# A change to a kernel

A Trainium2 kernel in Tile. Each change is traced through the code before it is run; then its result is given, and at the end why.

## The inputs

From the reference program:

~~~python
kernel_name = 'mk_pixart_seq_d2_seqx_r4_a295e5'
~~~

The reference program's inputs, by name, type and shape:

~~~text
x: float32 [16, 256, 256]
cond_1024: float32 [16, 256]
ctx_1024: float32 [16, 256, 256]
L0_xcond_w_ada: float32 [256, 2304]
L0_xcond_b_ada: float32 [2304]
L0_xcond_w_qkv: float32 [256, 768]
L0_xcond_b_qkv: float32 [768]
L0_xcond_w_so: float32 [256, 256]
L0_xcond_b_so: float32 [256]
L0_xcond_w_q: float32 [256, 256]
L0_xcond_b_q: float32 [256]
L0_xcond_w_kv: float32 [256, 512]
L0_xcond_b_kv: float32 [512]
L0_xcond_w_co: float32 [256, 256]
L0_xcond_b_co: float32 [256]
L0_xcond_w_m1: float32 [256, 2048]
L0_xcond_b_m1: float32 [2048]
L0_xcond_w_m2: float32 [1024, 256]
L0_xcond_b_m2: float32 [256]
L1_xcond_Wq: float32 [256, 256]
L1_xcond_bq: float32 [256]
L1_xcond_Wkv: float32 [256, 512]
L1_xcond_bkv: float32 [512]
L1_xcond_Wp: float32 [256, 256]
L1_xcond_bp: float32 [256]
L1_xcond_Wss_q: float32 [256, 512]
L1_xcond_bss_q: float32 [512]
L1_xcond_Wss_kv: float32 [256, 512]
L1_xcond_bss_kv: float32 [512]
~~~

## The kernel

This version passes the check below. Parts that the changes do not touch are left out, as marked.

~~~python
from bisect import insort
from contextlib import ExitStack
from itertools import chain
import concourse.bass as bass
import concourse.tile as tile
from concourse import mybir
from concourse.bass import ds, ts
from concourse.masks import make_identity
from concourse._compat import with_exitstack
F32 = mybir.dt.float32
AF = mybir.ActivationFunctionType
ALU = mybir.AluOpType
AX = mybir.AxisListType
PSUM = bass.MemoryType.PSUM
P = 128
B, L, C = 16, 256, 256
NH, DH = 16, 16
WIN, SHIFT = 128, 64
HID = 1024
TOPK = 16
NCC = C // P
NT = L // P
NHC = HID // P
QSCALE = 0.25
EPS0, EPS1 = 1e-6, 1e-5
TAKEN = -(2.0 ** 126)
NW = 32
SWITCH, ISSUE = 0.1, 0.1
OWN = {"PE": 0.0, "DVE": 0.13, "ACT": 0.1, "POOL": 0.05, "SP": 0.0}
LAG = {"PE": 0.22, "DVE": 0.14, "ACT": 0.18, "POOL": 0.1, "SP": 0.2}
# ... lines 31 to 55 stand in the diff
                    continue
                same = [k for k in {*buf.writers, *buf.readers} if key is None or k is None or k == key]
                for k in same:
                    if k in buf.writers:
                        o.after.add(buf.writers[k])
                    if how == "w":
                        o.after.update(buf.readers.get(k, ()))
        for how, items in (("r", r), ("w", w)):
            for item in items:
                buf, key = item if isinstance(item, tuple) else (item, None)
                if how == "r":
                    buf.readers.setdefault(key, []).append(o)
                else:
                    if key is None:
                        buf.writers, buf.readers = {}, {}
                    buf.writers[key] = o
                    buf.readers[key] = []
        o.after.discard(o)
        for p in o.after:
            p.before.append(o)
        o.waits = len(o.after)
        self.ops.append(o)
        return o
    def order(self):
# ... lines 80 to 88 left out
        free = {e: 0.0 for e in ("PE", "DVE", "ACT", "POOL", "SP")}
        mode = None
        slots = {k: [(0.0, n) for n in range(len(v))] for k, v in self.tiles.items()}
        ready = {e: [] for e in free}
        for o in self.ops:
            if not o.waits:
                insort(ready[o.eng], (o.due, o.n, 0.0, o))
        done, open_users = [], {}
        while len(done) < len(self.ops):
            best = None
            for e, queue in ready.items():
# ... lines 100 to 124 left out
                first = min(f[0] for f in found)
                pick = min((f for f in found if f[0] <= first + NEAR), key=lambda f: f[1:3])
                if best is None or pick[0] < best[0]:
                    best = pick
            if best is None:
                raise RuntimeError(f"stuck after {len(done)} of {len(self.ops)} pieces: "
                                   f"{ {e: [(q[1], [b.kind for b in q[3].uses if b.slot is None]) for q in v[:5]] for e, v in ready.items()} }")
            start, _, n, at, o = best
# ... lines 133 to 139 stand in the diff
            for b in o.takes:
                b.slot = slots[b.kind].pop(0)[1]
                given[b.kind] += 1
                open_users[b] = len(b.users)
            for b in o.uses:
                open_users[b] -= 1
                if not open_users[b]:
                    insort(slots[b.kind], (max(u.end for u in b.users), b.slot))
# ... lines 148 to 154 stand in the diff
        return done
    def run(self):
        for o in self.order():
            for b in o.takes:
                b.t = self.tiles[b.kind][b.slot]
            o.emit()
@with_exitstack
def pixart_two_blocks(ctx: ExitStack, tc: tile.TileContext, i: dict, out: bass.AP):
# ... lines 163 to 309 stand in the diff
        "x": (5, [P, NT, C]), "cx": (3, [P, NT, C]), "st": (4, [P, NT, 6]), "mv": (4, [P, NT, 2]), "xn": (2, [P, NT, C]),
        "xT": (3, [P, NCC, L]), "q": (2, [P, NCC, L]), "q2": (2, [P, NCC, 2, L]),
        "k2": (4, [P, NCC, 2, L]), "v": (4, [P, NT, NH, NW]), "gate": (3, [P, 2, C]), "nm": (4, [P, P]), "nmT": (2, [P, L]),
        "top": (8, [P, 2, TOPK]), "ntop": (8, [P, 2]), "rest": (5, [P, 2, L]), "prT": (5, [P, 2, L]),
        "pTT": (5, [P, 4, P]), "pTO": (5, [P, 4, P]), "tr": (3, [P, 16, NW]), "rec": (3, [P, 16]), "on": (3, [P, 16, DH]),
        "oT": (2, [P, NCC, L]), "gated": (1, [P, NT, C]), "ma": (3, [P, L]), "mb": (3, [P, L]), "h": (12, [P, L]),
    }
    tiles = {k: [sb.tile(s, F32, name=f"{k}{n}") for n in range(c)] for k, (c, s) in shapes.items()}
    for kind, count in (("W", 8),):
        tiles[kind] = [ps.tile([P, 512], F32, name=f"{kind}{n}") for n in range(count)]
# ... lines 320 to 323 left out
    plan = Plan(tiles)
    op = plan.op
    def rolled(ap, b):
        return ((ap[b, SHIFT:SHIFT + P], slice(0, P), 0), (ap[b, SHIFT + P:L], slice(0, L - P - SHIFT), 1),
                (ap[b, 0:SHIFT], slice(P - SHIFT, P), 1))
    def heads_of(ap):
        return ap.rearrange("p (h d) -> p h d", d=DH)
    def load_x(b):
        x = Buf("x")
# ... lines 333 to 364 stand in the diff
            nc.gpsimd.tensor_tensor(m, m, neg_half, ALU.pow)
        op("POOL", 1.02, scales, r=[mv], w=[mv])
        for t in range(NT):
            op("POOL", 0.53, lambda t=t: nc.gpsimd.tensor_scalar(
                xn.t[:, t, :], x.t[:, t, :], mv.t[:, t, 0:1], mv.t[:, t, 1:2], ALU.subtract, ALU.mult),
               r=[x, mv], w=[(xn, t)])
        return xn
    def turned(x, also):
        w = Buf("W")
        def emit():
# ... lines 375 to 410 stand in the diff
        w = product(xT, wt, n0, [y])
        for m in range(NCC):
# ... lines 413 to 420 stand in the diff
    def values(xT, wt, n0):
        v, w = Buf("v"), Buf("W")
# ... lines 423 to 431 stand in the diff
    def probs_turned(pr, scale):
        w, pT = Buf("W"), Buf("pTT")
        def emit():
# ... lines 435 to 447 stand in the diff
            on.t[:, ds(first, n // NW), :], tr.t[:, :n // NW, 0:DH], rec.t[:, :n // NW].unsqueeze(2).to_broadcast([P, n // NW, DH]), ALU.mult),
           r=[tr, rec], w=[(on, first)])
    def turned_back(on, oT, m, q0, nq):
        op("DVE", 0.07 + nq * 0.00117, lambda: nc.vector.transpose(
            oT.t[:, m, ds(q0, nq)], on.t[:, :2 * nq // NW].rearrange("p (a q) d -> p q a d", a=2)), r=[on], w=[(oT, (m, q0))])
    def projected(oT, wt):
        pp = Buf("W")
# ... lines 455 to 462 stand in the diff
        def all_of_them():
            for piece in pieces:
                for j, s in zip(groups, banks):
                    emit(slice(32 * j, 32 * j + 32), s.t, *piece)
        made = op("PE", cost, all_of_them, r=r, w=banks, also=also, mode=32, after=after)
        return banks, made
    def weighted(pTs, v, m, pieces, cost):
        po = Buf("W")
        def emit():
            for a, kt, part, q0, nq, first, last in pieces:
                for j, pT in enumerate(pTs):
                    nc.tensor.matmul(po.t[ds(NW * j, NW), ds(q0, nq)], v.t[:, kt, 8 * m + 2 * j + a, :],
                                     pT.t.rearrange("p n q -> p (n q)")[:, ds(part, nq)], start=first, stop=last)
        op("PE", cost, emit, r=[*pTs, v], w=[po], mode=33)
        return po
    def maxima(banks, nm, groups, cols):
        for j, s in enumerate(banks):
            op("DVE", 0.61, lambda j=j, s=s: nc.vector.tensor_reduce(
                nm.t[:, ds(j, groups, step=4)], s.t.rearrange("p (g k) -> p g k", g=groups), AX.X, ALU.max, negate=True),
               r=[s], w=[(nm, j)])
    def lower(nms, q2, chunks):
        w, nmT = Buf("W"), Buf("nmT")
        rows = 8 * len(chunks)
        def emit():
            for t, nm in enumerate(nms):
                nc.tensor.transpose(w.t[:, ts(t, P)], nm.t, ident)
        op("PE", 0.28, emit, r=nms, w=[w], also=[nmT], mode=128)
        op("ACT", 0.32, lambda: nc.scalar.copy(nmT.t[:rows, :], w.t[:rows, :L]), r=[w], w=[nmT])
        def send():
# ... lines 492 to 504 stand in the diff
        v = values(xT, w_qkv, 2 * C)
        oT = Buf("oT")
        nms = [Buf("nm") for t in range(NT)]
        for t in range(NT):
# ... lines 509 to 515 stand in the diff
            on, pTs = Buf("on"), [Buf("pTO") for j in range(4)]
# ... lines 517 to 534 stand in the diff
        oT = Buf("oT")
        for m in range(NCC):
            for t in range(NT):
                pTs = []
                for jj in range(4 // TG):
                    due = b + (2 * m + t) / 4 + jj / (16 / TG)
                    plan.due = due - TG / 32
# ... lines 542 to 548 stand in the diff
                        plan.due = due + n / 32
                        found.append(topk_begun(s, top))
                    for n, f in enumerate(found):
# ... lines 552 to 575 stand in the diff
        op("ACT", 0.72, exps, r=[s, ntop], w=[pr])
        return top, rest, pr
    def topk_ended(top, rest, pr):
# ... lines 579 to 631 stand in the diff
            nms = [Buf("nm") for t in range(NT)]
# ... lines 633 to 639 stand in the diff
            on = Buf("on")
            for a in range(2):
# ... lines 642 to 650 stand in the diff
        op("DVE", 0.62, lambda: nc.vector.tensor_tensor(
            x.t.rearrange("p t c -> p (t c)"), x.t.rearrange("p t c -> p (t c)"), pp.t, ALU.add), r=[x, pp], w=[x])
# ... lines 653 to 659 stand in the diff
        total, gone = sum(o.cost for o in pieces), 0.0
# ... lines 661 to 675 stand in the diff
            topk_attention(xs[b], *ready.pop(b), b)
        first = len(plan.ops)
        if b + 1 < B:
            before(b + 1)
        stage(first, b + AHEAD[0], b + AHEAD[1])
        first = len(plan.ops)
        if b:
            plan.tag = ("mlp", b - 1)
# ... lines 684 to 694 left out
_OUTS = [((B, L, C), 'float32')]
def kernel(**inputs):
# ... lines 697 to 707 left out
    shape, dtype = _OUTS[0]
# ... lines 709 to 713 left out
~~~

## The check

Each version is built for the chip and then run in the instruction-level simulator with its race detector on. The run must end, and the outputs must be finite and agree with the reference within bounds. A version can fail by a data race, a semaphore race, a deadlock, NaN or inf, wrong values, a read of memory that it has not written, or a refusal by the build. The simulator fills memory that was never written with NaN and refuses most reads of bytes that still belong to an earlier tile. Tile gives a tile its slot at its first write; tiles of one tag take their slots in the order in which the code first writes them, while other ready work may be reordered; a deadlock over slots is found when the kernel is built.

## Change 1, to the kernel above

~~~diff
--- before.py
+++ after.py
@@ -31,25 +31,30 @@
 LOOK, NEAR, MODE_DUE = 100, 0.22, 0.1
 TG, KEEP = 4, 0.1
 AHEAD, AFTER = (-0.2, 0.61), (0.08, 1.33)
+LN_ACT = ()
+TH1 = 0
+GATE_ACT = ()
+ADD_ACT = 0
 LOOSE = ("W",)
 class Buf:
-    def __init__(self, kind):
-        self.kind, self.t, self.slot, self.rank = kind, None, None, None
+    def __init__(self, kind, t=None):
+        self.kind, self.t, self.slot, self.rank = kind, t, None, None
         self.writers, self.readers, self.users = {}, {}, []
 class Op:
-    __slots__ = ("tag", "eng", "cost", "emit", "due", "mode", "takes", "uses", "after", "before", "waits", "start", "end", "n")
+    __slots__ = ("tag", "eng", "cost", "hold", "own", "emit", "due", "mode", "takes", "uses", "after", "before", "waits", "start", "end", "n")
 class Plan:
     def __init__(self, tiles):
         self.tiles, self.ops, self.due, self.tag = tiles, [], 0.0, None
-    def op(self, eng, cost, emit, r=(), w=(), also=(), mode=None, after=()):
+    def op(self, eng, cost, emit, r=(), w=(), also=(), mode=None, after=(), hold=None, own=None):
         o = Op()
+        o.hold, o.own = cost if hold is None else hold, OWN[eng] if own is None else own
         o.eng, o.cost, o.emit, o.mode, o.n = eng, cost, emit, mode, len(self.ops)
         o.due, o.tag = self.due, self.tag
         o.after, o.before, o.takes, o.uses = {*after}, [], [], []
         for how, items in (("r", r), ("w", w), ("a", also)):
             for item in items:
                 buf, key = item if isinstance(item, tuple) else (item, None)
-                if o not in buf.users:
+                if buf.kind is not None and o not in buf.users:
                     buf.users.append(o)
                     o.uses.append(buf)
                 if how == "a":
@@ -133,7 +138,7 @@
             o.start = start
             ready[o.eng].remove((o.due, o.n, at, o))
             o.end = start + o.cost + LAG[o.eng]
-            free[o.eng] = start + (ISSUE if o.eng == "SP" else o.cost)
+            free[o.eng] = start + o.hold
             if o.eng == "PE":
                 mode = o.mode
             o.takes = [b for b in o.uses if b.slot is None]
@@ -148,7 +153,7 @@
             for s in o.before:
                 s.waits -= 1
                 if not s.waits:
-                    at = max(p.end - (LAG[p.eng] - OWN[p.eng] if p.eng == s.eng else 0.0) for p in s.after)
+                    at = max(p.end - (LAG[p.eng] - p.own if p.eng == s.eng else 0.0) for p in s.after)
                     insort(ready[s.eng], (s.due, s.n, at, s))
             done.append(o)
         self.span = max(free.values())
@@ -163,147 +168,21 @@
     nc = tc.nc
     const = ctx.enter_context(tc.tile_pool(name="const", bufs=1))
     dram = ctx.enter_context(tc.tile_pool(name="dram", bufs=1, space=bass.MemoryType.DRAM))
-    early = ExitStack()
-    ps_t = early.enter_context(tc.tile_pool(name="ps_t", bufs=2, space=PSUM))
-    ps_g = early.enter_context(tc.tile_pool(name="ps_g", bufs=2, space=PSUM))
+    def fixed(name, shape):
+        return Buf(None, const.tile(shape, F32, name=name))
     ident = const.tile([P, P], F32, name="ident")
     make_identity(nc, ident)
-    even = const.tile([P, 1], F32, name="even")
-    odd = const.tile([P, 1], F32, name="odd")
     neg_half = const.tile([P, NT], F32, name="neg_half")
     nc.gpsimd.memset(neg_half, -0.5)
+    masks = const.tile([P, 2], F32, name="masks")
+    qmasks = const.tile([P, 2], F32, name="qmasks")
+    ones = const.tile([P, 2], F32, name="ones")
     by_head = ident.rearrange("p (g two d) -> p g two d", two=2, d=DH)
-    nc.vector.tensor_reduce(even, by_head[:, :, 0, :], AX.XY, ALU.add)
-    nc.vector.tensor_reduce(odd, by_head[:, :, 1, :], AX.XY, ALU.add)
-    col_of, rows = {}, 0
-    with tc.tile_pool(name="bias_rows", bufs=1) as brp:
-        names = ["L0_xcond_b_ada", "L0_xcond_b_qkv", "L0_xcond_b_q", "L0_xcond_b_kv", "L0_xcond_b_m1",
-                 "L1_xcond_bq", "L1_xcond_bkv", "L1_xcond_bss_q", "L1_xcond_bss_kv"]
-        total = sum(i[n].shape[0] // P for n in names)
-        brows = brp.tile([total, P], F32, name="brows")
-        for n in names:
-            k = i[n].shape[0] // P
-            nc.sync.dma_start(brows[rows:rows + k, :], i[n].rearrange("(r p) -> r p", p=P))
-            col_of[n] = rows
-            rows += k
-        pb = ps_t.tile([P, 512], F32, tag="t", name="pb")
-        nc.tensor.transpose(pb[:, :total], brows, ident[:total, :total])
-        bcol = const.tile([P, total], F32, name="bcol")
-        nc.vector.tensor_copy(bcol, pb[:, :total])
-    def col(name, chunk):
-        c = col_of[name] + chunk
-        return bcol[:, c:c + 1]
-    masks = const.tile([P, 2], F32, name="masks")
-    nc.vector.tensor_copy(masks[:, 0:1], even)
-    nc.vector.tensor_copy(masks[:, 1:2], odd)
-    qmasks = const.tile([P, 2], F32, name="qmasks")
-    nc.vector.tensor_scalar(qmasks, masks, QSCALE, None, ALU.mult)
-    ones = const.tile([P, 2], F32, name="ones")
     by_pair = ident.rearrange("p (g c) -> p g c", c=2 * DH)
     for par in range(2):
+        nc.vector.tensor_reduce(masks[:, par:par + 1], by_head[:, :, par, :], AX.XY, ALU.add)
         nc.vector.tensor_reduce(ones[:, par:par + 1], by_pair[:, :, DH * (1 - par):DH * (1 - par) + 1], AX.XY, ALU.add)
-    qbias, kbias = {}, {}
-    for kind, qn, kn, k0 in (("self", "L0_xcond_b_qkv", "L0_xcond_b_qkv", 2), ("topk", "L0_xcond_b_q", "L0_xcond_b_kv", 0),
-                             ("last", "L1_xcond_bq", "L1_xcond_bkv", 0)):
-        qb = const.tile([P, 2, NCC], F32, name=f"qb_{kind}")
-        kb = const.tile([P, 2, NCC], F32, name=f"kb_{kind}")
-        for par in range(2):
-            nc.vector.tensor_scalar(qb[:, par, :], bcol[:, ds(col_of[qn], NCC)],
-                                    QSCALE if kind == "topk" else qmasks[:, par:par + 1], None, ALU.mult)
-            nc.vector.tensor_scalar(kb[:, par, :], bcol[:, ds(col_of[kn] + k0, NCC)], masks[:, par:par + 1],
-                                    0.0 if kind == "topk" else ones[:, par:par + 1], ALU.mult, ALU.add)
-        qbias[kind], kbias[kind] = qb, kb
-    half = const.tile([P, 2 * NHC], F32, name="half")
-    nc.vector.tensor_scalar(half, bcol[:, ds(col_of["L0_xcond_b_m1"], 2 * NHC)], 0.5, None, ALU.mult)
-    def weight(name, eng):
-        w = i[name]
-        k, n = w.shape
-        t = const.tile([P, k // P, n], F32, name=f"w_{name}")
-        eng.dma_start(t, w.rearrange("(c p) n -> p c n", p=P))
-        return t
-    last_row = const.tile([P, C], F32, name="last_row")
-    ada_shift = const.tile([P, 3, NCC, B], F32, name="ada_shift")
-    ada_scale = const.tile([P, 3, NCC, B], F32, name="ada_scale")
-    ss_scale = {s: const.tile([P, NCC, B], F32, name=f"ss_scale_{s}") for s in ("q", "kv")}
-    ss_bias = {s: const.tile([P, NCC, B], F32, name=f"ss_bias_{s}") for s in ("q", "kv")}
-    gates_dram = dram.tile([B, 3, 2, C], F32, name="gates_dram")
-    with tc.tile_pool(name="cond", bufs=1) as cp:
-        cond = cp.tile([B, C], F32, name="cond")
-        nc.scalar.dma_start(cond, i["cond_1024"])
-        w_ada = cp.tile([P, NCC, 9 * C], F32, name="w_ada")
-        for c in range(NCC):
-            (nc.sync, nc.scalar)[c].dma_start(w_ada[:, c, :], i["L0_xcond_w_ada"][c * P:(c + 1) * P, :])
-        w_qkv = weight("L0_xcond_w_qkv", nc.sync)
-        w_so = weight("L0_xcond_w_so", nc.sync)
-        w_co = weight("L0_xcond_w_co", nc.sync)
-        w1_p = weight("L1_xcond_Wp", nc.sync)
-        w_ss = {}
-        for s, n in (("q", "L1_xcond_Wss_q"), ("kv", "L1_xcond_Wss_kv")):
-            w_ss[s] = cp.tile([P, NCC, 2 * C], F32, name=f"w_ss_{s}")
-            nc.gpsimd.dma_start(w_ss[s], i[n].rearrange("(c p) n -> p c n", p=P))
-        nc.gpsimd.dma_start(last_row, i["L1_xcond_bp"].partition_broadcast(P))
-        b_gate = cp.tile([B, 3, C], F32, name="b_gate")
-        b_proj = cp.tile([B, 3, C], F32, name="b_proj")
-        for g, n in enumerate(("L0_xcond_b_so", "L0_xcond_b_co", "L0_xcond_b_m2")):
-            off = (3 * g + 2) * C
-            nc.gpsimd.dma_start(b_gate[:, g, :], i["L0_xcond_b_ada"][off:off + C].partition_broadcast(B))
-            nc.gpsimd.dma_start(b_proj[:, g, :], i[n].partition_broadcast(B))
-        scond = cp.tile([B, C], F32, name="scond")
-        nc.scalar.activation(scond, cond, AF.Tanh, scale=0.5)
-        nc.vector.scalar_tensor_tensor(scond, scond, 1.0, cond, ALU.add, ALU.mult)
-        nc.vector.tensor_scalar(scond, scond, 0.5, None, ALU.mult)
-        pc = ps_t.tile([P, 512], F32, tag="t", name="pc")
-        for c in range(NCC):
-            nc.tensor.transpose(pc[:, ts(c, B)], scond[:, ts(c, P)], ident[:B, :B])
-        condT = cp.tile([P, NCC, B], F32, name="condT")
-        nc.vector.tensor_copy(condT.rearrange("p c b -> p (c b)"), pc[:, :NCC * B])
-        def columns(dst, w, first, bias0, plus_one):
-            pm = ps_g.tile([P, 512], F32, tag="g", name="pm")
-            for m in range(NCC):
-                for c in range(NCC):
-                    nc.tensor.matmul(pm[:, ts(m, B)], w[:, c, ds((first + m) * P, P)], condT[:, c, :],
-                                     start=c == 0, stop=c == NCC - 1)
-            for m in range(NCC):
-                b = bcol[:, bias0 + first + m:bias0 + first + m + 1]
-                if plus_one:
-                    nc.vector.tensor_scalar(dst[:, m, :], pm[:, ts(m, B)], b, 1.0, ALU.add, ALU.add)
-                else:
-                    nc.vector.tensor_scalar(dst[:, m, :], pm[:, ts(m, B)], b, None, ALU.add)
-        for g in range(3):
-            columns(ada_shift[:, g], w_ada, 6 * g, col_of["L0_xcond_b_ada"], False)
-            columns(ada_scale[:, g], w_ada, 6 * g + 2, col_of["L0_xcond_b_ada"], True)
-        for s in ("q", "kv"):
-            columns(ss_scale[s], w_ss[s], 0, col_of[f"L1_xcond_bss_{s}"], True)
-            columns(ss_bias[s], w_ss[s], 2, col_of[f"L1_xcond_bss_{s}"], False)
-        value_bias = {}
-        for kind, n, k0, w in (("self", "L0_xcond_b_qkv", 4, w_so), ("topk", "L0_xcond_b_kv", 2, w_co),
-                               ("last", "L1_xcond_bkv", 2, w1_p)):
-            bv = cp.tile([P, NCC, P], F32, name=f"bv_{kind}")
-            nc.vector.tensor_copy(bv, bcol[:, ds(col_of[n] + k0, NCC)].unsqueeze(2).to_broadcast([P, NCC, P]))
-            pv = ps_g.tile([P, 512], F32, tag="g", name="pv")
-            for c in range(NCC):
-                nc.tensor.matmul(pv[:, :C], bv[:, c, :], w[:, c, :], start=c == 0, stop=c == NCC - 1)
-            if kind == "last":
-                nc.vector.tensor_tensor(last_row, pv[:, :C], last_row, ALU.add)
-            else:
-                g = ("self", "topk").index(kind)
-                nc.vector.tensor_tensor(b_proj[:, g, :], pv[:B, :C], b_proj[:, g, :], ALU.add)
-        grow = cp.tile([B, 3, 2, C], F32, name="grow")
-        for g in range(3):
-            pg = ps_g.tile([P, 512], F32, tag="g", name="pg")
-            for c in range(NCC):
-                nc.tensor.matmul(pg[:B, :C], condT[:, c, :], w_ada[:, c, ds((3 * g + 2) * C, C)],
-                                 start=c == 0, stop=c == NCC - 1)
-            nc.vector.tensor_tensor(grow[:, g, 0, :], pg[:B, :C], b_gate[:, g, :], ALU.add)
-            nc.vector.tensor_tensor(grow[:, g, 1, :], grow[:, g, 0, :], b_proj[:, g, :], ALU.mult)
-        nc.sync.dma_start(gates_dram, grow)
-    w_kv = weight("L0_xcond_w_kv", nc.sync)
-    w_q = weight("L0_xcond_w_q", nc.sync)
-    w_m1 = weight("L0_xcond_w_m1", nc.sync)
-    w_m2 = weight("L0_xcond_w_m2", nc.sync)
-    w1_q = weight("L1_xcond_Wq", nc.sync)
-    w1_kv = weight("L1_xcond_Wkv", nc.sync)
-    early.close()
+    nc.vector.tensor_scalar(qmasks, masks, QSCALE, None, ALU.mult)
     sb = ctx.enter_context(tc.tile_pool(name="sb", bufs=1))
     ps = ctx.enter_context(tc.tile_pool(name="ps", bufs=1, space=PSUM))
     shapes = {
@@ -333,32 +212,44 @@
         def emit():
             for src, parts, t in rolled(i["x"], b):
                 nc.sync.dma_start(x.t[parts, t, :], src)
-        op("SP", 3.0, emit, w=[x])
+        op("SP", 3.0, emit, w=[x], hold=1.5)
         return x
     def load_cx(b):
         cx = Buf("cx")
-        op("SP", 3.0, lambda: nc.sync.dma_start(cx.t, i["ctx_1024"][b].rearrange("(t p) c -> p t c", p=P)), w=[cx])
+        op("SP", 3.0, lambda: nc.sync.dma_start(cx.t, i["ctx_1024"][b].rearrange("(t p) c -> p t c", p=P)), w=[cx], hold=0.7)
         return cx
     def gate(x, b, g):
         row = Buf("gate")
-        op("SP", 3.0, lambda: nc.sync.dma_start(row.t, gates_dram[b, g].partition_broadcast(P)), w=[row])
+        op("SP", 3.0, lambda: nc.sync.dma_start(row.t, gates[g].t[b].partition_broadcast(P)),
+           r=[gates[g]], w=[row], hold=0.5)
         op("POOL", 1.3, lambda: nc.gpsimd.tensor_tensor(
             x.t, x.t, row.t[:, 1, :].unsqueeze(1).to_broadcast([P, NT, C]), ALU.add), r=[x, row], w=[x])
         return row
-    def add_gated(x, pp, row):
+    def add_gated(x, pp, row, name):
         gated = Buf("gated")
-        op("DVE", 0.62, lambda: nc.vector.tensor_tensor(
+        if name in GATE_ACT:
+            op("ACT", 0.48, lambda: nc.scalar.copy(gated.t.rearrange("p t c -> p (t c)"), pp.t), r=[pp], w=[gated])
+            op("POOL", 1.25, lambda: nc.gpsimd.tensor_tensor(gated.t, gated.t, row.t[:, 0, :].unsqueeze(1).to_broadcast([P, NT, C]), ALU.mult), r=[gated, row], w=[gated])
+        else:
+          op("DVE", 0.62, lambda: nc.vector.tensor_tensor(
             gated.t, pp.t.rearrange("p (t c) -> p t c", t=NT), row.t[:, 0, :].unsqueeze(1).to_broadcast([P, NT, C]),
             ALU.mult), r=[pp, row], w=[gated])
         op("POOL", 1.25, lambda: nc.gpsimd.tensor_tensor(x.t, x.t, gated.t, ALU.add), r=[x, gated], w=[x])
-    def normalized(x, eps):
+    def normalized(x, eps, name):
         st, mv, xn = Buf("st"), Buf("mv"), Buf("xn")
         def stats():
             for t in range(NT):
                 nc.vector.bn_stats(st.t[:, t, :], x.t[:, t, :])
             for t in range(NT):
                 nc.vector.bn_aggr(mv.t[:, t, 0:2], st.t[:, t, :])
-        op("DVE", 0.9, stats, r=[x], w=[st, mv])
+        if name in LN_ACT:
+            for t in range(NT):
+                op("ACT", 0.5, lambda t=t: nc.scalar.activation(xn.t[:, t, :], x.t[:, t, :], AF.Identity, accum_out=mv.t[:, t, 0:1]), r=[x], w=[(mv, t), (xn, t)])
+            op("POOL", 0.35, lambda: nc.gpsimd.tensor_scalar(mv.t[:, :, 0], mv.t[:, :, 0], -1 / C, None, ALU.mult), r=[mv], w=[mv])
+            for t in range(NT):
+                op("ACT", 0.6, lambda t=t: nc.scalar.activation(xn.t[:, t, :], x.t[:, t, :], AF.Square, bias=mv.t[:, t, 0:1], accum_out=mv.t[:, t, 1:2]), r=[x, (mv, t)], w=[(mv, t), (xn, t)])
+        else:
+            op("DVE", 0.9, stats, r=[x], w=[st, mv])
         def scales():
             m = mv.t[:, :, 1]
             nc.gpsimd.tensor_scalar(m, m, eps, None, ALU.add)
@@ -375,36 +266,36 @@
             for c in range(NCC):
                 for t in range(NT):
                     nc.tensor.transpose(w.t[:, ds(c * L + t * P, P)], x.t[:, t, ts(c, P)], ident)
-        op("PE", 0.5, emit, r=[x], w=[w], also=also, mode=128)
+        op("PE", 0.47, emit, r=[x], w=[w], also=also, mode=128)
         return w
-    def channel_major(x, scale=None, bias=None, b=0):
+    def channel_major(x, g=None, b=0):
         xT = Buf("xT")
         w = turned(x, [xT])
-        if scale is None:
+        if g is None:
             op("ACT", 0.5, lambda: nc.scalar.copy(xT.t.rearrange("p c l -> p (c l)"), w.t), r=[w], w=[xT])
             return xT
         def emit():
             for c in range(NCC):
                 nc.scalar.activation(xT.t[:, c, :], w.t[:, ts(c, L)], AF.Identity,
-                                     bias=bias[:, c, b:b + 1], scale=scale[:, c, b:b + 1])
-        op("ACT", 0.92, emit, r=[w], w=[xT])
+                                     bias=ada["shift", g].t[:, c, b:b + 1], scale=ada["scale", g].t[:, c, b:b + 1])
+        op("ACT", 0.92, emit, r=[w, ada["shift", g], ada["scale", g]], w=[xT])
         return xT
     def product(xT, wt, n0, also):
         w = Buf("W")
         def emit():
             for m in range(2):
                 for c in range(NCC):
-                    nc.tensor.matmul(w.t[:, ts(m, L)], wt[:, c, ds(n0 + m * P, P)], xT.t[:, c, :],
+                    nc.tensor.matmul(w.t[:, ts(m, L)], wt.t[:, c, ds(n0 + m * P, P)], xT.t[:, c, :],
                                      start=c == 0, stop=c == NCC - 1)
-        op("PE", 1.73, emit, r=[xT], w=[w], also=also, mode=128)
+        op("PE", 1.73, emit, r=[xT, wt], w=[w], also=also, mode=128)
         return w
     def queries(xT, wt, kind):
         q = Buf("q")
         w = product(xT, wt, 0, [q])
         def emit():
             for m in range(NCC):
-                nc.scalar.activation(q.t[:, m, :], w.t[:, ts(m, L)], AF.Identity, bias=qbias[kind][:, 0, m:m + 1], scale=QSCALE)
-        op("ACT", 0.73, emit, r=[w], w=[q])
+                nc.scalar.activation(q.t[:, m, :], w.t[:, ts(m, L)], AF.Identity, bias=qbias[kind].t[:, 0, m:m + 1], scale=QSCALE)
+        op("ACT", 0.73, emit, r=[w, qbias[kind]], w=[q])
         return q
     def by_parity(xT, wt, n0, kind, buf, scale, bias):
         y = Buf(buf)
@@ -413,8 +304,8 @@
             def emit(m=m):
                 for par in range(2):
                     nc.scalar.activation(y.t[:, m, par, :], w.t[:, ts(m, L)], AF.Identity,
-                                         bias=bias[kind][:, par, m:m + 1], scale=scale[:, par:par + 1])
-            op("ACT", 0.9, emit, r=[w], w=[(y, m)])
+                                         bias=bias[kind].t[:, par, m:m + 1], scale=scale[:, par:par + 1])
+            op("ACT", 0.9, emit, r=[w, bias[kind]], w=[(y, m)])
         return y
     def keys(xT, wt, n0, kind):
         return by_parity(xT, wt, n0, kind, "k2", masks, kbias)
@@ -423,9 +314,9 @@
         def emit():
             for t in range(NT):
                 for c in range(NCC):
-                    nc.tensor.matmul(w.t[:, ts(t, C)], xT.t[:, c, ts(t, P)], wt[:, c, ds(n0, C)],
+                    nc.tensor.matmul(w.t[:, ts(t, C)], xT.t[:, c, ts(t, P)], wt.t[:, c, ds(n0, C)],
                                      start=c == 0, stop=c == NCC - 1)
-        op("PE", 1.73, emit, r=[xT], w=[w], also=[v], mode=128)
+        op("PE", 1.73, emit, r=[xT, wt], w=[w], also=[v], mode=128)
         op("ACT", 0.5, lambda: nc.scalar.copy(v.t[:, :, :, 0:DH], w.t.rearrange("p (t h d) -> p t h d", t=NT, d=DH)),
            r=[w], w=[v])
         return v
@@ -435,13 +326,13 @@
             flat = pr.t.rearrange("p a k -> p (a k)")
             for n in range(4):
                 nc.tensor.transpose(w.t[:, ts(n, P)], flat[:, ts(n, P)], ident)
-        op("PE", 0.5, emit, r=[pr], w=[w], also=[pT], mode=128)
+        op("PE", 0.47, emit, r=[pr], w=[w], also=[pT], mode=128)
         flat = lambda: pT.t.rearrange("p n q -> p (n q)")
         op("ACT", 0.5, lambda: nc.scalar.activation(flat(), w.t, AF.Copy, scale=scale), r=[w], w=[pT])
         return pT
     def divided(po, on, first, n):
         tr, rec = Buf("tr"), Buf("rec")
-        op("DVE", 0.07 + n * 0.00133, lambda: nc.vector.transpose(
+        op("DVE", 0.13 + n * 0.0012, lambda: nc.vector.transpose(
             tr.t[:, :n // NW].rearrange("p q d -> p (q d)"), po.t[:, :n]), r=[po], w=[tr])
         op("DVE", 0.16, lambda: nc.vector.reciprocal(rec.t[:, :n // NW], tr.t[:, :n // NW, DH]), r=[tr], w=[rec])
         op("POOL", 0.06 + n * 0.0013, lambda: nc.gpsimd.tensor_tensor(
@@ -455,8 +346,8 @@
         def emit():
             for t in range(NT):
                 for c in range(NCC):
-                    nc.tensor.matmul(pp.t[:, ts(t, C)], oT.t[:, c, ts(t, P)], wt[:, c, :], start=c == 0, stop=c == NCC - 1)
-        op("PE", 1.73, emit, r=[oT], w=[pp], mode=128)
+                    nc.tensor.matmul(pp.t[:, ts(t, C)], oT.t[:, c, ts(t, P)], wt.t[:, c, :], start=c == 0, stop=c == NCC - 1)
+        op("PE", 1.73, emit, r=[oT, wt], w=[pp], mode=128)
         return pp
     def four(pieces, emit, cost, r, also=(), after=(), groups=range(4)):
         banks = [Buf("W") for j in groups]
@@ -492,13 +383,129 @@
             for n, m in enumerate(chunks):
                 for a in range(2):
                     nc.sync.dma_start(q2.t[DH * (1 - a)::NW, m, a, :], nmT.t[ds(8 * n + 4 * a, 4), :])
-        op("SP", 2.2, send, r=[nmT], w=[(q2, m) for m in chunks])
+        op("SP", 2.2, send, r=[nmT], w=[(q2, m) for m in chunks], hold=0.4 * len(chunks) * 2)
     def exponentials(banks, pTs):
         for s, pT in zip(banks, pTs):
             op("ACT", 0.5, lambda s=s, pT=pT: nc.scalar.activation(pT.t.rearrange("p n q -> p (n q)"), s.t, AF.Exp),
                r=[s], w=[pT])
+    bias_names = ["L0_xcond_b_qkv", "L0_xcond_b_ada", "L0_xcond_b_q", "L0_xcond_b_kv", "L0_xcond_b_m1",
+                  "L1_xcond_bq", "L1_xcond_bkv", "L1_xcond_bss_q", "L1_xcond_bss_kv"]
+    col_of, total = {}, 0
+    for n in bias_names:
+        col_of[n] = total
+        total += i[n].shape[0] // P
+    bcol = fixed("bcol", [P, total])
+    half = fixed("half", [P, 2 * NHC])
+    qbias = {k: fixed(f"qb_{k}", [P, 2, NCC]) for k in ("self", "topk", "last")}
+    kbias = {k: fixed(f"kb_{k}", [P, 2, NCC]) for k in ("self", "topk", "last")}
+    weights = {n: fixed(f"w_{n}", [P, i[n].shape[0] // P, i[n].shape[1]]) for n in (
+        "L0_xcond_w_qkv", "L0_xcond_w_so", "L0_xcond_w_q", "L0_xcond_w_kv", "L0_xcond_w_co", "L0_xcond_w_m1", "L0_xcond_w_m2",
+        "L1_xcond_Wq", "L1_xcond_Wkv", "L1_xcond_Wp")}
+    w_qkv, w_so, w_q, w_kv, w_co, w_m1, w_m2, w1_q, w1_kv, w1_p = weights.values()
+    ada = {(how, g): fixed(f"ada_{how}_{g}", [P, NCC, B]) for how in ("shift", "scale") for g in (0, 1, 2, "q", "kv")}
+    condT = fixed("condT", [P, NCC, B])
+    last_row = fixed("last_row", [P, C])
+    gates = [Buf(None, dram.tile([B, 2, C], F32, name=f"gates_{g}")) for g in range(3)]
+    def col(name, chunk):
+        c = col_of[name] + chunk
+        return bcol.t[:, c:c + 1]
+    def load_weight(n):
+        buf, k = weights[n], i[n].shape[0] * i[n].shape[1] / 256
+        op("SP", 2.0 + 0.0026 * k, lambda: nc.sync.dma_start(buf.t, i[n].rearrange("(c p) n -> p c n", p=P)), w=[buf],
+           hold=max(0.5, 0.0026 * k))
+    def biases_loaded():
+        rows = Buf("h")
+        def emit():
+            for n in bias_names:
+                k = i[n].shape[0] // P
+                nc.sync.dma_start(rows.t[col_of[n]:col_of[n] + k, :P], i[n].rearrange("(r p) -> r p", p=P))
+        op("SP", 4.7, emit, w=[rows], hold=2.7)
+        return rows
+    def biases(rows):
+        w = Buf("W")
+        op("PE", 0.2, lambda: nc.tensor.transpose(w.t[:, :total], rows.t[:total, :P], ident[:total, :total]), r=[rows], w=[w], mode=128)
+        op("DVE", 0.2, lambda: nc.vector.tensor_copy(bcol.t, w.t[:, :total]), r=[w], w=[bcol])
+    def attention_biases(kind, qn, kn, k0):
+        def emit():
+            for par in range(2):
+                nc.vector.tensor_scalar(qbias[kind].t[:, par, :], bcol.t[:, ds(col_of[qn], NCC)],
+                                        QSCALE if kind == "topk" else qmasks[:, par:par + 1], None, ALU.mult)
+                nc.vector.tensor_scalar(kbias[kind].t[:, par, :], bcol.t[:, ds(col_of[kn] + k0, NCC)], masks[:, par:par + 1],
+                                        0.0 if kind == "topk" else ones[:, par:par + 1], ALU.mult, ALU.add)
+        op("DVE", 0.65, emit, r=[bcol], w=[qbias[kind], kbias[kind]])
+    def conditioned():
+        y, sy, w = Buf("h"), Buf("h"), Buf("W")
+        op("SP", 2.0, lambda: nc.sync.dma_start(y.t[:B, :], i["cond_1024"]), w=[y], hold=0.4)
+        op("ACT", 1.7, lambda: nc.scalar.activation(sy.t[:B, :], y.t[:B, :], AF.Tanh, scale=0.5), r=[y], w=[sy])
+        def silu():
+            nc.vector.scalar_tensor_tensor(sy.t[:B, :], sy.t[:B, :], 1.0, y.t[:B, :], ALU.add, ALU.mult)
+            nc.vector.tensor_scalar(sy.t[:B, :], sy.t[:B, :], 0.5, None, ALU.mult)
+        op("DVE", 0.8, silu, r=[y, sy], w=[sy])
+        def emit():
+            for c in range(NCC):
+                nc.tensor.transpose(w.t[:, ts(c, B)], sy.t[:B, ts(c, P)], ident[:B, :B])
+        op("PE", 0.3, emit, r=[sy], w=[w], mode=128)
+        op("DVE", 0.2, lambda: nc.vector.tensor_copy(condT.t.rearrange("p c b -> p (c b)"), w.t[:, :NCC * B]), r=[w], w=[condT])
+    def ada_piece(src):
+        w = Buf("rest")
+        op("SP", 2.7, lambda: nc.sync.dma_start(w.t, src.rearrange("(c p) n -> p c n", p=P)), w=[w], hold=0.7)
+        return w
+    def ada_columns(dst, src, bias, chunk, plus_one):
+        w, pm = ada_piece(src), Buf("W")
+        def emit():
+            for m in range(NCC):
+                for c in range(NCC):
+                    nc.tensor.matmul(pm.t[:, ts(m, B)], w.t[:, c, ts(m, P)], condT.t[:, c, :], start=c == 0, stop=c == NCC - 1)
+        op("PE", 1.7, emit, r=[w, condT], w=[pm], mode=128)
+        def out_of_it():
+            for m in range(NCC):
+                if plus_one:
+                    nc.vector.tensor_scalar(dst.t[:, m, :], pm.t[:, ts(m, B)], col(bias, chunk + m), 1.0, ALU.add, ALU.add)
+                else:
+                    nc.vector.tensor_scalar(dst.t[:, m, :], pm.t[:, ts(m, B)], col(bias, chunk + m), None, ALU.add)
+        op("DVE", 0.32, out_of_it, r=[pm, bcol], w=[dst])
+    def value_bias(n, k0, w):
+        bv, pv = Buf("h"), Buf("W")
+        rep = lambda: bv.t.rearrange("p (c q) -> p c q", c=NCC)
+        op("DVE", 0.35, lambda: nc.vector.tensor_copy(
+            rep(), bcol.t[:, ds(col_of[n] + k0, NCC)].unsqueeze(2).to_broadcast([P, NCC, P])), r=[bcol], w=[bv])
+        def emit():
+            for c in range(NCC):
+                nc.tensor.matmul(pv.t[:, :C], rep()[:, c, :], w.t[:, c, :], start=c == 0, stop=c == NCC - 1)
+        op("PE", 0.86, emit, r=[bv, w], w=[pv], mode=128)
+        return pv
+    def gate_rows(g, proj, value=None):
+        rows = Buf("gate")
+        off = (3 * g + 2) * C
+        def emit():
+            nc.sync.dma_start(rows.t[:B, 0, :], i["L0_xcond_b_ada"][off:off + C].partition_broadcast(B))
+            nc.sync.dma_start(rows.t[:B, 1, :], i[proj].partition_broadcast(B))
+        op("SP", 3.0, emit, w=[rows], hold=1.0)
+        w, pg = ada_piece(i["L0_xcond_w_ada"][:, off:off + C]), Buf("W")
+        if value:
+            pv = value_bias(*value)
+            op("DVE", 0.34, lambda: nc.vector.tensor_tensor(rows.t[:B, 1, :], pv.t[:B, :C], rows.t[:B, 1, :], ALU.add), r=[pv, rows], w=[rows])
+        def product():
+            for c in range(NCC):
+                nc.tensor.matmul(pg.t[:B, :C], condT.t[:, c, :], w.t[:, c, :], start=c == 0, stop=c == NCC - 1)
+        op("PE", 0.86, product, r=[w, condT], w=[pg], mode=128)
+        def both():
+            nc.vector.tensor_tensor(rows.t[:B, 0, :], pg.t[:B, :C], rows.t[:B, 0, :], ALU.add)
+            nc.vector.tensor_tensor(rows.t[:B, 1, :], rows.t[:B, 0, :], rows.t[:B, 1, :], ALU.mult)
+        op("DVE", 0.75, both, r=[pg, rows], w=[rows])
+        op("SP", 2.5, lambda: nc.sync.dma_start(gates[g].t, rows.t[:B]), r=[rows], w=[gates[g]], hold=0.5)
+    def ada_of(g):
+        for how, n in (("shift", 3 * g), ("scale", 3 * g + 1)):
+            ada_columns(ada[how, g], i["L0_xcond_w_ada"][:, n * C:(n + 1) * C], "L0_xcond_b_ada", n * NCC, how == "scale")
+    def ss_of(s):
+        for how, n in (("scale", 0), ("shift", 1)):
+            ada_columns(ada[how, s], i[f"L1_xcond_Wss_{s}"][:, n * C:(n + 1) * C], f"L1_xcond_bss_{s}", n * NCC, how == "scale")
+    def last_bias():
+        op("SP", 2.5, lambda: nc.sync.dma_start(last_row.t, i["L1_xcond_bp"].partition_broadcast(P)), w=[last_row], hold=0.5)
+        pv = value_bias("L1_xcond_bkv", 2, w1_p)
+        op("DVE", 0.34, lambda: nc.vector.tensor_tensor(last_row.t, pv.t[:, :C], last_row.t, ALU.add), r=[pv, last_row], w=[last_row])
     def self_attention(x, b):
-        xT = channel_major(normalized(x, EPS0), ada_scale[:, 0], ada_shift[:, 0], b)
+        xT = channel_major(normalized(x, EPS0, "self"), 0, b)
         row = gate(x, b, 0)
         q2 = by_parity(xT, w_qkv, 0, "self", "q2", qmasks, qbias)
         k2 = keys(xT, w_qkv, C, "self")
@@ -509,7 +516,7 @@
             banks, _ = four([(2 * m + a, m, a) for m in range(NCC) for a in range(2)],
                             lambda rows, s, n, m, a, t=t: nc.tensor.matmul(
                                 s[:, ts(n, P)], q2.t[rows, m, a, ts(t, P)], k2.t[rows, m, a, ts(t, P)], start=True, stop=True),
-                            0.95, [q2, k2], [nms[t]])
+                            0.88, [q2, k2], [nms[t]])
             maxima(banks, nms[t], 4, 4)
         lower(nms, q2, range(NCC))
         for m in range(NCC):
@@ -517,18 +524,18 @@
             banks, _ = four([(2 * a + t, a, t) for a in range(2) for t in range(NT)],
                             lambda rows, s, n, a, t, m=m: nc.tensor.matmul(
                                 s[:, ts(n, P)], k2.t[rows, m, a, ts(t, P)], q2.t[rows, m, a, ts(t, P)], start=True, stop=True),
-                            0.95, [(q2, m), (k2, m)], pTs)
+                            0.88, [(q2, m), (k2, m)], pTs)
             exponentials(banks, pTs)
             po = weighted(pTs, v, m, [(a, t, (2 * a + t) * P, (2 * a + t) * P, P, True, True)
-                                      for a in range(2) for t in range(NT)], 0.5)
+                                      for a in range(2) for t in range(NT)], 0.88)
             divided(po, on, 0, 512)
             turned_back(on, oT, m, 0, L)
-        add_gated(x, projected(oT, w_so), row)
+        add_gated(x, projected(oT, w_so), row, "self")
     def topk_prepared(x, cx, b):
         cT = channel_major(cx)
         k2 = keys(cT, w_kv, 0, "topk")
         v = values(cT, w_kv, C)
-        xT = channel_major(normalized(x, EPS0), ada_scale[:, 1], ada_shift[:, 1], b)
+        xT = channel_major(normalized(x, EPS0, "topk"), 1, b)
         row = gate(x, b, 1)
         return queries(xT, w_q, "topk"), k2, v, row
     def topk_attention(x, q, k2, v, row, b):
@@ -542,7 +549,7 @@
                     tops = [Buf("top") for j in range(TG)]
                     banks, made = four([()], lambda rows, s, t=t, m=m: nc.tensor.matmul(
                         s, q.t[rows, m, ts(t, P)], k2.t[rows, m, :, :], start=True, stop=True),
-                        1.06, [q, k2], tops, [last_of["topk"]] if "topk" in last_of else [], range(TG * jj, TG * jj + TG))
+                        0.88, [q, k2], tops, [last_of["topk"]] if "topk" in last_of else [], range(TG * jj, TG * jj + TG))
                     last_of["topk"] = made
                     found = []
                     for n, (s, top) in enumerate(zip(banks, tops)):
@@ -552,24 +559,24 @@
                         plan.due = due + (n + TG) / 32
                         pTs.append(topk_ended(*f))
                 po = weighted(pTs, v, m, [(a, kt, (2 * a + kt) * P, a * P, P, kt == 0, kt == NT - 1)
-                                          for a in range(2) for kt in range(NT)], 0.5)
+                                          for a in range(2) for kt in range(NT)], 0.88)
                 on = Buf("on")
                 divided(po, on, 0, 256)
                 turned_back(on, oT, m, t * P, P)
-        add_gated(x, projected(oT, w_co), row)
+        add_gated(x, projected(oT, w_co), row, "topk")
     last_of = {}
     def topk_begun(s, top):
         ntop, rest, pr = Buf("ntop"), Buf("rest"), Buf("prT")
         def first():
             for a in range(2):
                 nc.vector.max(top.t[:, a, 0:8], s.t[:, ts(a, L)])
-        op("DVE", 0.68, first, r=[s], w=[(top, 0)])
+        op("DVE", 0.67, first, r=[s], w=[(top, 0)], own=0.0)
         op("POOL", 0.22, lambda: nc.gpsimd.tensor_scalar(ntop.t[:, 0:2], top.t[:, :, 0], -1.0, None, ALU.mult),
            r=[(top, 0)], w=[ntop])
         def without():
             for a in range(2):
                 nc.vector.match_replace(rest.t[:, a, :], top.t[:, a, 0:8], s.t[:, ts(a, L)], TAKEN)
-        op("DVE", 0.8, without, r=[s, (top, 0)], w=[rest])
+        op("DVE", 0.79, without, r=[s, (top, 0)], w=[rest], own=0.0)
         def exps():
             for a in range(2):
                 nc.scalar.activation(pr.t[:, a, :], s.t[:, ts(a, L)], AF.Exp, bias=ntop.t[:, a:a + 1])
@@ -579,53 +586,57 @@
         def second():
             for a in range(2):
                 nc.vector.max(top.t[:, a, 8:16], rest.t[:, a, :])
-        op("DVE", 0.68, second, r=[rest], w=[(top, 1)])
+        op("DVE", 0.67, second, r=[rest], w=[(top, 1)], own=0.0)
         def without():
             for a in range(2):
                 nc.vector.match_replace(rest.t[:, a, :], top.t[:, a, 8:16], rest.t[:, a, :], TAKEN)
-        op("DVE", 0.8, without, r=[rest, (top, 1)], w=[rest])
+        op("DVE", 0.79, without, r=[rest, (top, 1)], w=[rest])
         op("POOL", 1.25, lambda: nc.gpsimd.tensor_tensor(pr.t, rest.t, pr.t, ALU.mult), r=[rest, pr], w=[pr])
         return probs_turned(pr, 1.0 / TAKEN)
     def feed_forward(x, b):
-        xT = channel_major(normalized(x, EPS0), ada_scale[:, 2], ada_shift[:, 2], b)
+        xT = channel_major(normalized(x, EPS0, "mlp"), 2, b)
         row = gate(x, b, 2)
         def half_product(n0, also):
             w = Buf("W")
             def emit():
                 for c in range(NCC):
-                    nc.tensor.matmul(w.t[:, :L], w_m1[:, c, ds(n0, P)], xT.t[:, c, :], start=c == 0, stop=c == NCC - 1)
-            op("PE", 0.86, emit, r=[xT], w=[w], also=also, mode=128)
+                    nc.tensor.matmul(w.t[:, :L], w_m1.t[:, c, ds(n0, P)], xT.t[:, c, :], start=c == 0, stop=c == NCC - 1)
+            op("PE", 0.86, emit, r=[xT, w_m1], w=[w], also=also, mode=128)
             return w
         hs = []
         for f in range(NHC):
             ma, mb, h = Buf("ma"), Buf("mb"), Buf("h")
             pa = half_product(f * P, [h, ma])
             op("ACT", 0.36, lambda pa=pa, h=h, f=f: nc.scalar.activation(
-                h.t, pa.t[:, :L], AF.Tanh, bias=half[:, f:f + 1], scale=0.5), r=[pa], w=[h])
+                h.t, pa.t[:, :L], AF.Tanh, bias=half.t[:, f:f + 1], scale=0.5), r=[pa, half], w=[h])
             op("ACT", 0.36, lambda pa=pa, ma=ma, f=f: nc.scalar.activation(
-                ma.t, pa.t[:, :L], AF.Identity, bias=col("L0_xcond_b_m1", f)), r=[pa], w=[ma])
+                ma.t, pa.t[:, :L], AF.Identity, bias=col("L0_xcond_b_m1", f)), r=[pa, bcol], w=[ma])
             pb = half_product(HID + f * P, [mb])
             op("ACT", 0.36, lambda pb=pb, mb=mb, f=f: nc.scalar.activation(
-                mb.t, pb.t[:, :L], AF.Identity, bias=half[:, NHC + f:NHC + f + 1], scale=0.5), r=[pb], w=[mb])
+                mb.t, pb.t[:, :L], AF.Identity, bias=half.t[:, NHC + f:NHC + f + 1], scale=0.5), r=[pb, half], w=[mb])
             op("POOL", 0.7, lambda mb=mb, ma=ma: nc.gpsimd.tensor_tensor(mb.t, ma.t, mb.t, ALU.mult), r=[ma, mb], w=[mb])
-            op("DVE", 0.34, lambda mb=mb, h=h: nc.vector.scalar_tensor_tensor(
+            if TH1:
+                op("ACT", 0.3, lambda mb=mb, h=h: nc.scalar.activation(h.t, h.t, AF.Identity, bias=1.0), r=[h], w=[h])
+                op("POOL", 0.7, lambda mb=mb, h=h: nc.gpsimd.tensor_tensor(h.t, h.t, mb.t, ALU.mult), r=[h, mb], w=[h])
+            else:
+              op("DVE", 0.34, lambda mb=mb, h=h: nc.vector.scalar_tensor_tensor(
                 h.t, h.t, 1.0, mb.t, ALU.add, ALU.mult), r=[h, mb], w=[h])
             hs.append(h)
         pp = Buf("W")
         for t in range(NT):
             def emit(t=t):
                 for f in range(NHC):
-                    nc.tensor.matmul(pp.t[:, ts(t, C)], hs[f].t[:, ts(t, P)], w_m2[:, f, :], start=f == 0, stop=f == NHC - 1)
-            op("PE", 3.46, emit, r=hs, w=[(pp, t)], mode=128)
-        add_gated(x, pp, row)
+                    nc.tensor.matmul(pp.t[:, ts(t, C)], hs[f].t[:, ts(t, P)], w_m2.t[:, f, :], start=f == 0, stop=f == NHC - 1)
+            op("PE", 3.46, emit, r=[*hs, w_m2], w=[(pp, t)], mode=128)
+        add_gated(x, pp, row, "mlp")
     def last_attention(x, b):
         cx = load_cx(b)
-        cT = channel_major(normalized(cx, EPS1), ss_scale["kv"], ss_bias["kv"], b)
+        cT = channel_major(normalized(cx, EPS1, "lastc"), "kv", b)
         k2 = keys(cT, w1_kv, 0, "last")
         v = values(cT, w1_kv, C)
-        xT = channel_major(normalized(x, EPS1), ss_scale["q"], ss_bias["q"], b)
+        xT = channel_major(normalized(x, EPS1, "last"), "q", b)
         op("POOL", 1.3, lambda: nc.gpsimd.tensor_tensor(
-            x.t, x.t, last_row.unsqueeze(1).to_broadcast([P, NT, C]), ALU.add), r=[x], w=[x])
+            x.t, x.t, last_row.t.unsqueeze(1).to_broadcast([P, NT, C]), ALU.add), r=[x, last_row], w=[x])
         q2 = by_parity(xT, w1_q, 0, "last", "q2", qmasks, qbias)
         oT = Buf("oT")
         for m in range(NCC):
@@ -633,7 +644,7 @@
             for t in range(NT):
                 banks, _ = four([(a,) for a in range(2)], lambda rows, s, a, t=t, m=m: nc.tensor.matmul(
                     s[:, ts(a, L)], q2.t[rows, m, a, ts(t, P)], k2.t[rows, m, a, :], start=True, stop=True),
-                    1.0, [(q2, m), (k2, m)], [nms[t]])
+                    0.88, [(q2, m), (k2, m)], [nms[t]])
                 maxima(banks, nms[t], 2, 4)
             lower(nms, q2, [m])
         for m in range(NCC):
@@ -642,9 +653,9 @@
                 pTs = [Buf("pTO") for j in range(4)]
                 banks, _ = four([(kt,) for kt in range(NT)], lambda rows, s, kt, a=a, m=m: nc.tensor.matmul(
                     s[:, ts(kt, L)], k2.t[rows, m, a, ts(kt, P)], q2.t[rows, m, a, :], start=True, stop=True),
-                    0.95, [(q2, m), (k2, m)], pTs)
+                    0.88, [(q2, m), (k2, m)], pTs)
                 exponentials(banks, pTs)
-                po = weighted(pTs, v, m, [(a, kt, kt * L, 0, L, kt == 0, kt == NT - 1) for kt in range(NT)], 0.9)
+                po = weighted(pTs, v, m, [(a, kt, kt * L, 0, L, kt == 0, kt == NT - 1) for kt in range(NT)], 0.88)
                 divided(po, on, 8 * a, 256)
             turned_back(on, oT, m, 0, L)
         pp = projected(oT, w1_p)
@@ -653,7 +664,7 @@
         def emit():
             for dst, parts, t in rolled(out, b):
                 nc.sync.dma_start(dst, x.t[parts, t, :])
-        op("SP", 2.5, emit, r=[x])
+        op("SP", 2.5, emit, r=[x], hold=1.5)
     xs, ready = {}, {}
     def stage(first, due0, due1):
         pieces = plan.ops[first:]
@@ -661,15 +672,43 @@
         for o in pieces:
             o.due = due0 + (due1 - due0) * gone / total
             gone += o.cost
-    def before(b):
-        xs[b] = load_x(b)
-        cx = load_cx(b)
+    def before(b, cx=None):
+        if cx is None:
+            xs[b], cx = load_x(b), load_cx(b)
         plan.tag = ("self", b)
         self_attention(xs[b], b)
         plan.tag = ("prep", b)
         ready[b] = topk_prepared(xs[b], cx, b)
-    before(0)
+    xs[0] = load_x(0)
+    conditioned()
+    rows = biases_loaded()
+    load_weight("L0_xcond_w_qkv")
+    biases(rows)
+    ada_of(0)
+    attention_biases("self", "L0_xcond_b_qkv", "L0_xcond_b_qkv", 2)
+    cx0 = load_cx(0)
+    load_weight("L0_xcond_w_kv")
+    attention_biases("topk", "L0_xcond_b_q", "L0_xcond_b_kv", 0)
+    load_weight("L0_xcond_w_so")
+    gate_rows(0, "L0_xcond_b_so", ("L0_xcond_b_qkv", 4, w_so))
+    ada_of(1)
+    load_weight("L0_xcond_w_q")
+    load_weight("L0_xcond_w_co")
+    gate_rows(1, "L0_xcond_b_co", ("L0_xcond_b_kv", 2, w_co))
+    before(0, cx0)
     stage(0, -1.0, 0.0)
+    first = len(plan.ops)
+    ada_of(2)
+    gate_rows(2, "L0_xcond_b_m2")
+    op("DVE", 0.2, lambda: nc.vector.tensor_scalar(half.t, bcol.t[:, ds(col_of["L0_xcond_b_m1"], 2 * NHC)], 0.5, None, ALU.mult),
+       r=[bcol], w=[half])
+    for n in ("L0_xcond_w_m1", "L0_xcond_w_m2", "L1_xcond_Wkv", "L1_xcond_Wq", "L1_xcond_Wp"):
+        load_weight(n)
+    attention_biases("last", "L1_xcond_bq", "L1_xcond_bkv", 0)
+    ss_of("kv")
+    ss_of("q")
+    last_bias()
+    stage(first, -0.6, 0.3)
     for b in range(B + 1):
         if b < B:
             plan.tag = ("topk", b)
~~~

### Trace

1. Hunks in order.
 - Constants `LN_ACT`, `TH1`, `GATE_ACT`, `ADD_ACT`, all empty or 0.
 - `Buf` takes an optional tile. `Plan.op` gains `hold` and `own` and keeps buffers of kind `None` out of `uses`.
 - `order` uses `o.hold` and `p.own`.
 - The straight-line preamble (pools `ps_t`, `ps_g`, `bias_rows`, `cond`) goes. `masks` and `ones` are reduced directly.
 - DMA pieces get `hold`. `gate` reads `gates[g]`. `add_gated` and `normalized` gain branches.
 - `channel_major`, `product`, `queries`, `by_parity`, `values` and `projected` take fixed buffers.
 - New planned loads, bias, conditioning, ada and gate pieces use kinds `h`, `rest`, `gate`, `W`.
 - Costs change. The feed-forward and last block name their weights. Start-up calls and one `stage` call are added.

2. Fixed buffers in the planner. `fixed` returns `Buf(None, const.tile(...))`, so `t` is set and `slot` stays None. Could `o.takes` grab one and index `slots[None]`? `takes` comes from `o.uses`, and the append is guarded by `buf.kind is not None`. The reader and writer maps are filled outside that guard, so fixed buffers still produce `after` edges.

3. Distinct tiles. Could several fixed tiles share one slot of a `bufs=1` pool? `sb.tile(s, F32, name=f"{k}{n}")` already makes many simultaneously live tiles in a `bufs=1` pool, told apart by `name`. The names here are all distinct: `ada_shift_0`, `ada_scale_kv`, `gates_0` to `gates_2`.

4. SBUF space, per partition in bytes, small tiles rounded to 32.
 - Working kinds: x 10240, cx 6144, st 256, mv 128, xn 4096, xT 6144, q 4096, q2 8192, k2 16384, v 16384, gate 6144, nm 2048, nmT 2048, top 1024, ntop 256, rest/prT/pTT/pTO 40960, tr 6144, rec 192, on 3072, oT 4096, gated 2048, ma and mb 6144, h 12288. Sum 158528.
 - Constants: weights 6144+2048+2048+4096+2048+16384+8192+2048+4096+2048 = 49152, ident 512, four small ones 128, bcol 256, half 64, six bias tiles 192, ada 10 x 128 = 1280, condT 128, last_row 1024. Sum 52736.
 - Total 211264. The Trainium skill's SBUF page leaves about 208 KiB = 212992. The old permanent set was 211200 (`even` and `odd` 64 more, no `condT`). The growth is 64 bytes, with about 1,500 left.
 PSUM: the early pools are gone and `W` has its 8 banks.

5. Who writes each fixed buffer before its first reader is registered? An edge exists only when the writer's `op` call comes first.
 - `condT`: `conditioned()` is called before every `ada_of`.
 - `bcol`: `biases(rows)` comes before `ada_of(0)` and `attention_biases`.
 - `w_qkv`, `w_kv`, `w_so`, `w_q`, `w_co` are loaded before `before(0, cx0)`. `w_so` precedes `gate_rows(0, ...)` and `w_co` precedes `gate_rows(1, ...)`.
 - `ada` 0 and 1, `qbias` and `kbias` self and topk, gates 0 and 1 all precede `before(0)`.
 - `ada` 2, gates 2, `half`, `w_m1`, `w_m2`, the three L1 weights, the last biases, `ss_of` and `last_bias` come before the `for b` loop. The feed-forward is tagged `b - 1` under `if b`, so it is registered later.
 All have a writer first.

6. Does each reader declare what it reads? `product`: `r=[xT, wt]`. `queries`: `qbias[kind]`. `by_parity`: `bias[kind]`. `channel_major`: both ada buffers. `gate`: `gates[g]`. The `ma` activation uses `col(...)` and lists `bcol`; the two using `half` list it. `ada_columns` lists `bcol`; `value_bias` lists `bcol` and `w`; the `x` addition lists `last_row`. `masks`, `qmasks` and `ones` are emitted before the plan runs. No omission among the printed lines.

7. Bias rows. The chunk counts are qkv 6, ada 18, q 2, kv 4, m1 16, bq 2, bkv 4, bss 4 and 4, total 60. The rows go to `rows.t[0:60, :128]` of an `h` tile, and exactly `[:60, :P]` is transposed into `[128, 60]`. `total` inside `stage` is local, so the closure keeps 60.

8. Conditioning. `y.t[:16, :]` is 256 wide. tanh writes `sy`, then (sy+1)*y and times 0.5, equal to the old formula. Two transposes write columns 0-15 and 16-31, and 32 columns are copied out.

9. Ada indices. For g=0, shift n=0 has chunk 0 and scale n=1 has chunk 2; for g=1 they are 6 and 8; for g=2, 12 and 14. These match old 6g and 6g+2. `src` is [256,256], giving [128,2,256], the shape of `rest`. For ss, scale is chunk 0 and shift chunk 2, as before. Group m=0 closes before m=1 starts in the same bank. The PSUM page says the second start clears bits, not data, so columns 0-15 survive.

10. Gates. g=0: off=512; g=2: off=2048. Row 0 becomes the product plus the ada bias, and row 1 becomes row 0 times (projection bias plus value term), as in `grow`. Each DVE addition has one PSUM input, which is legal. Is the DRAM round trip ordered? Store and broadcast load go through the same dram tile, the load is emitted after the store through `r=[gates[g]]`, and Tile adds the wait. `gate` reads `gates[g].t[b]`, [2,256] broadcast to 128.

11. Closures. `load_weight` binds `buf` and `n` per call. The local `product` in `gate_rows` does not touch the outer one. The ten names unpack ten weights in matching order. `g is None` lets g=0 through.

12. Slots in the planner. Could the new pieces end in "stuck"? `gate` has 3 slots: the two early `rows` end at their stores, then item 0's rows for g=0 and g=1 hold two, leaving one for `gate_rows(2)`. `rest` pieces wait only on `condT`, whose chain uses `h` and `W`. `pv` is released by a DVE addition that does not need `pg`. No cycle shows. The ranking lines are left out, so this rests on the printed chains.

13. Inactive branches: empty tuples and 0 keep the old DVE ops. `hold` and `own` feed only the time model, while `waits` still enforces every edge.

14. Forecast: no fault was found. The riskiest new access is the broadcast read of `gates[g].t[b]` after the planned store, closed by `r=[gates[g]]`. The residual risk is a stuck plan through the unseen ranking, or the narrow space margin. A pass is expected.

Verdict before the run: it passes the check (chance of passing: 84 in 100).

### Result

The version passed the check.

## Why change 1 passed

A near version read memory that it had not written, or went out of bounds:

~~~text
RuntimeError: Attempt to read data for sbuf tensor bcol_205 (id: 119) accessed memory that's uninitialized
~~~

From that version to this one:

~~~diff
--- before.py
+++ after.py
@@ -684,6 +684,6 @@
     rows = biases_loaded()
     load_weight("L0_xcond_w_qkv")
+    biases(rows)
     ada_of(0)
-    biases(rows)
     attention_biases("self", "L0_xcond_b_qkv", "L0_xcond_b_qkv", 2)
     cx0 = load_cx(0)
~~~

The rule comes from the planner's code: an edge follows the order of the `op` calls. A reader waits for `buf.writers[k]` only if the writer is already recorded. A writer recorded later takes `buf.readers.get(k, ())` into `after`, so it waits for the reader.

The place most easily broken is `bcol`, written by the DVE copy in `biases(rows)` and read by `out_of_it` in `ada_columns` through `col(bias, chunk + m)`, with `r=[pm, bcol]`. Here `biases(rows)` is called before `ada_of(0)`, so each of those reads waits for the copy.

The near version differs only in calling `ada_of(0)` first. Its readers then find no writer, and the copy is planned after them. `run` emits in that planned order, so Tile sees a read of a tile that nothing has written. The message names `bcol_205` as uninitialized. It does not name the reading instruction, but `out_of_it` of `ada_of(0)` is the likely one, because `attention_biases` follows the copy in both versions.

The old preamble wrote `bcol` in plain program order before `columns` ran, so the planner had no part in it. Gates, weights and `condT` are also written by earlier calls. The near version on a chip: not run.

The trace in hindsight. Step 5 decided it: it checks the call order per buffer, and its line "`bcol`: `biases(rows)` comes before `ada_of(0)` and `attention_biases`" names the pair that the near version breaks, `biases(rows)` before `ada_of(0)`. Step 5 also says "An edge exists only when the writer's `op` call comes first". With the reader first there is an edge too, reversed: the writer waits for the reader. Step 12 says "`rest` pieces wait only on `condT`". Their product also takes a `W` bank, freed for `ada_columns` by a piece that reads `bcol`. Recounted, 158528 + 52736 = 211264, about 1,500 under the usable space of about 208 KiB, and the 60 bias rows hold. Step 12 rested on the printed chains, with the ranking lines left out. The pass settles its stuck-plan doubt and the space doubt of step 14.

To carry over. When straight-line set-up is moved into a planner that derives edges from the order of its `op` calls, check for every fixed buffer that the writing call precedes each reading call, since a reversed pair makes the writer wait for the reader.
